# Graph layer: edge messages summed per node, grouped attention, MLP, layer norm

A Trainium2 kernel in Tile, and a series of changes to it. Each change is traced through the code, then its result is given.

The kernel walks 131072 edges in 128 blocks of 1024: GpSimd gathers source rows into `xs`, TensorE multiplies edge attributes by `we` into PSUM tiles `pe`, VectorE adds both into `msg`, and ScalarE applies Relu. `edge_sums` and `edge_place` then use one-hot matmuls to add the messages to the node chunks in `xT`. Between blocks, the `Work` streams interleave attention and dense layers for 16 chunks of 512 nodes, with TensorE kept in code order. Blocks below `NX` gather from `x` and add `be` by a matmul with `sel`; later blocks gather from `xb`, which already holds x plus `be`. Tile slots and generated semaphores order the engines, and a general path under `tc.If(wide > 0)` handles edge lists whose windows are too wide.

## The inputs

The reference program's inputs, by name, type and shape:

~~~text
x: float32 [8192, 256]
src: int32 [131072]
dst: int32 [131072]
edge_attr_64: float32 [131072, 64]
L0_gnn_w_e: float32 [64, 256]
L0_gnn_b_e: float32 [256]
L0_gnn_w1: float32 [256, 256]
L0_gnn_b1: float32 [256]
L0_gnn_w2: float32 [256, 256]
L0_gnn_b2: float32 [256]
L0_gnn_bn1_g: float32 [256]
L0_gnn_bn1_b: float32 [256]
L0_gnn_in_w: float32 [768, 256]
L0_gnn_in_b: float32 [768]
L0_gnn_out_w: float32 [256, 256]
L0_gnn_out_b: float32 [256]
L0_gnn_bn2_g: float32 [256]
L0_gnn_bn2_b: float32 [256]
L0_gnn_m_w1: float32 [256, 512]
L0_gnn_m_b1: float32 [512]
L0_gnn_m_w2: float32 [512, 256]
L0_gnn_m_b2: float32 [256]
L0_gnn_bn3_g: float32 [256]
L0_gnn_bn3_b: float32 [256]
~~~

## The kernel

This version passes the check below.

~~~python
from contextlib import ExitStack
import concourse.bass as bass
import concourse.tile as tile
from concourse import mybir
from concourse.bass import ds
from concourse.masks import make_identity
from concourse._compat import with_exitstack
FP = mybir.dt.float32
I32 = mybir.dt.int32
AF = mybir.ActivationFunctionType
ALU = mybir.AluOpType
AX = mybir.AxisListType
PSUM = bass.MemoryType.PSUM
DRAM = bass.MemoryType.DRAM
PE = mybir.EngineType.PE
P = 128
N, C, E, ED, H, NPG = 8192, 256, 131072, 64, 4, 32
DH = C // H
KC = C // P
BE = 1024
NB = E // BE
NH = 4
WN = P // NH
TJ = BE // NH // P
TB = NH * TJ
QR = 32
EQ = P // QR
NPB = N // NB
WB = 160
WL = 48
CH = 512
NCH = N // CH
BPC = NB // NCH
TN = CH // P
GT = P // NPG
NX = 20
ND = 2
NV = 26
TAIL = 104
AGG_ROWS = N + 2 * P
TE = 8
RS = 1.0 / (1.0 + 1e-5) ** 0.5
LN_EPS = 1e-5
REST = -1.0
VECS = ["b1", "b2", "bn1_g", "bn1_b", "in_b", "out_b", "bn2_g", "bn2_b", "m_b1", "m_b2", "bn3_g", "bn3_b"]
@with_exitstack
def gnn_kernel(ctx: ExitStack, tc: tile.TileContext, x, src, dst, edge_attr, w, out):
    nc = tc.nc
    const = ctx.enter_context(tc.tile_pool(name="const", bufs=1))
    dram = ctx.enter_context(tc.tile_pool(name="dram", bufs=1, space=DRAM))
    srcd = const.tile([P, ND * NH, TJ], I32, name="srcd")
    for b in range(ND):
        for m in range(EQ):
            (nc.sync, nc.scalar)[m % 2].dma_start(
                srcd[m * QR : (m + 1) * QR, b * NH : (b + 1) * NH, :],
                src[b * BE : (b + 1) * BE].rearrange("(g j r m) -> m r g j", j=TJ, r=QR, m=EQ)[m],
            )
    ident = const.tile([P, P], FP, name="ident")
    make_identity(nc, ident)
    iota_n = const.tile([P, WB], FP, name="iota_n")
    nc.gpsimd.iota(iota_n, pattern=[[1, WB]], base=0, channel_multiplier=0, allow_small_or_imprecise_dtypes=True)
    iota_p = const.tile([P, 1], FP, name="iota_p")
    nc.gpsimd.iota(iota_p, pattern=[[0, 1]], base=0, channel_multiplier=1, allow_small_or_imprecise_dtypes=True)
    eps_t = const.tile([P, 1], FP, name="eps_t")
    nc.vector.memset(eps_t, LN_EPS)
    sel = const.tile([P, P], FP, name="sel")
    nc.vector.memset(sel, 0.0)
    for h in range(2):
        nc.vector.memset(sel[h * ED : h * ED + 1, :], 1.0)
    xb = dram.tile([N, C], FP, name="xb")
    agg = dram.tile([AGG_ROWS, C], FP, name="agg")
    srci = const.tile([P, NB, TB], I32, name="srci")
    rel = const.tile([P, NB, TB], FP, name="rel")
    wrow = const.tile([P, NB], FP, name="wrow")
    width = const.tile([1, 1], I32, name="width")
    we = const.tile([P, C], FP, name="we")
    be = const.tile([P, C], FP, name="be")
    w1 = const.tile([P, KC, C], FP, name="w1")
    w2 = const.tile([P, KC, C], FP, name="w2")
    mw1 = const.tile([P, KC, 2 * C], FP, name="mw1")
    mw2 = const.tile([P, 2 * KC, C], FP, name="mw2")
    inT = const.tile([P, KC, 3 * C], FP, name="inT")
    outT = const.tile([P, KC, C], FP, name="outT")
    nrows = sum(w[v].shape[0] // P for v in VECS)
    vec = const.tile([P, nrows], FP, name="vec")
    col = {}
    r = 0
    for v in VECS:
        n = w[v].shape[0] // P
        col[v] = (r, n)
        r += n
    def v_(name, i=0, n=1):
        return vec[:, col[name][0] + i : col[name][0] + i + n]
    bd = const.tile([P, TN, H, GT, NPG], FP, name="bd")
    s1 = const.tile([P, KC], FP, name="s1")
    s2 = const.tile([P, KC], FP, name="s2")
    s3 = const.tile([P, KC], FP, name="s3")
    s12 = const.tile([P, KC], FP, name="s12")
    cA = const.tile([P, KC], FP, name="cA")
    c3 = const.tile([P, KC], FP, name="c3")
    fast = ExitStack()
    epool = fast.enter_context(tc.tile_pool(name="edge", bufs=1))
    npool = fast.enter_context(tc.tile_pool(name="node", bufs=1))
    pps = fast.enter_context(tc.tile_pool(name="fast_ps", bufs=1, space=PSUM))
    def bank():
        return pps.tile([P, CH], FP, name="at", tag="at", bufs=3)
    def bank2():
        return pps.tile([P, 2, CH], FP, name="pe", tag="pe", bufs=2)
    xs_of = {}
    def gather(b):
        xs = epool.tile([P, NH, TJ, C], FP, name="xs", tag="xs", bufs=4)
        for h in range(NH):
            for j in range(TJ):
                idx = srcd[:, b * NH + h, j : j + 1] if b < ND else srci[:, b, h * TJ + j : h * TJ + j + 1]
                nc.gpsimd.indirect_dma_start(
                    out=xs[:, h, j, :],
                    out_offset=None,
                    in_=x if b < NX else xb[:, :],
                    in_offset=bass.IndirectOffsetOnAxis(ap=idx, axis=0),
                )
        xs_of[b] = xs
    ea_of = {}
    def load_edges(b):
        ea = ea_of[b] = epool.tile([P, QR + NH * EQ * ED], FP, name="ea", tag="ea", bufs=2)
        for j in range(TJ):
            for i in range(ED // QR):
                p0, c0 = j * ED + i * QR, (1 - i) * QR
                nc.sync.dma_start(
                    ea[p0 : p0 + QR, c0 : c0 + NH * EQ * ED].rearrange("r (g d) -> r g d", g=NH),
                    edge_attr[b * BE : (b + 1) * BE, :].rearrange("(g j r m) d -> j r g (m d)", j=TJ, r=QR, m=EQ)[j],
                )
    gather(0)
    load_edges(0)
    gather(1)
    load_edges(1)
    eaT_of = {}
    def edge_transpose(b):
        ea = ea_of.pop(b)
        eaT = eaT_of[b] = epool.tile([P, NH * EQ, QR], FP, name="eaT", tag="eaT", bufs=2)
        nc.vector.transpose(eaT, ea[:, QR:].rearrange("p (g d) -> p g d", d=ED)[:, :, :QR])
    with tc.tile_pool(name="setup", bufs=1) as sp:
        srci_r = npool.tile([P, BE], I32, name="srci_r", tag="y")
        dsti_r = npool.tile([P, BE], I32, name="dsti_r", tag="h1")
        nc.sync.dma_start(srci_r, src.rearrange("(s e) -> s e", s=NB))
        nc.sync.dma_start(dsti_r, dst.rearrange("(s e) -> s e", s=NB))
        for h in range(2):
            nc.scalar.dma_start(we[h * ED : (h + 1) * ED, :], w["w_e"])
        nc.scalar.dma_start(be, w["b_e"][None, :].to_broadcast([P, C]))
        in_r = npool.tile([P, 3 * KC, C], FP, name="in_r", tag="m1")
        out_r = npool.tile([P, KC, C], FP, name="out_r", tag="vn")
        nc.scalar.dma_start(in_r, w["in_w"].rearrange("(o p) c -> p o c", p=P))
        vec_r = npool.tile([nrows, P], FP, name="vec_r", tag="pr")
        for v in VECS:
            r, n = col[v]
            nc.sync.dma_start(vec_r[r : r + n, :], w[v].rearrange("(r p) -> r p", p=P))
        nc.scalar.dma_start(out_r, w["out_w"].rearrange("(o p) c -> p o c", p=P))
        for b in range(2):
            edge_transpose(b)
            load_edges(b + 2)
        srcf = npool.tile([P, NH * TJ, EQ, QR], FP, name="srcf", tag="zT")
        nc.vector.tensor_copy(srcf, srci_r.rearrange("s (t r m) -> s t m r", r=QR, m=EQ))
        for h in range(NH):
            ps = bank()[:, : TJ * NB].rearrange("p (j s) -> p j s", j=TJ)
            for j in range(TJ):
                nc.tensor.transpose(ps[:, j, :], srcf[:, h * TJ + j].rearrange("s m r -> s (m r)"), ident)
            nc.vector.tensor_copy(srci[:, :, h * TJ : (h + 1) * TJ].rearrange("p s j -> p j s"), ps)
        nc.vector.memset(bd, 0.0)
        def turned(rows, cols, no):
            for o in range(no):
                ps = bank()[:, : KC * P].rearrange("p (k n) -> p k n", k=KC)
                for k in range(KC):
                    nc.tensor.transpose(ps[:, k, :], rows[:, o, k * P : (k + 1) * P], ident)
                nc.scalar.copy(cols[:, :, o * P : (o + 1) * P], ps)
        turned(in_r, inT, 3 * KC)
        ps = bank()[:, :nrows]
        nc.tensor.transpose(ps, vec_r, ident[:nrows, :nrows])
        nc.vector.tensor_copy(vec, ps)
        for s, g in ((s1, "bn1_g"), (s2, "bn2_g"), (s3, "bn3_g")):
            nc.vector.tensor_scalar(s, v_(g, 0, KC), RS, None, ALU.mult)
        nc.vector.tensor_add(s12, s1, s2)
        t1 = sp.tile([P, KC], FP, name="t1")
        t2 = sp.tile([P, KC], FP, name="t2")
        nc.vector.tensor_mul(t1, s1, v_("b2", 0, KC))
        nc.vector.tensor_mul(t2, s2, v_("out_b", 0, KC))
        nc.vector.tensor_add(t1, t1, v_("bn1_b", 0, KC))
        nc.vector.tensor_add(t2, t2, v_("bn2_b", 0, KC))
        nc.vector.tensor_add(cA, t1, t2)
        t3 = sp.tile([P, KC], FP, name="t3")
        nc.vector.tensor_mul(t3, s3, v_("m_b2", 0, KC))
        nc.vector.tensor_add(c3, t3, v_("bn3_b", 0, KC))
        turned(out_r, outT, KC)
        dstf = npool.tile([P, NH * TJ, EQ, QR], FP, name="dstf", tag="oT")
        nc.vector.tensor_copy(dstf, dsti_r.rearrange("s (t r m) -> s t m r", r=QR, m=EQ))
        dst3 = dstf.rearrange("s (h j) m r -> s h (j m r)", j=TJ)
        lo = sp.tile([P, NH], FP, name="lo")
        hi = sp.tile([P, NH], FP, name="hi")
        nc.vector.tensor_reduce(lo, dst3, AX.X, ALU.min)
        nc.vector.tensor_reduce(hi, dst3, AX.X, ALU.max)
        nc.vector.tensor_sub(dst3, dst3, lo[:, :, None].to_broadcast([P, NH, BE // NH]))
        for h in range(NH):
            ps = bank()[:, : TJ * NB].rearrange("p (j s) -> p j s", j=TJ)
            for j in range(TJ):
                nc.tensor.transpose(ps[:, j, :], dstf[:, h * TJ + j].rearrange("s m r -> s (m r)"), ident)
            nc.vector.tensor_copy(rel[:, :, h * TJ : (h + 1) * TJ].rearrange("p s j -> p j s"), ps)
        base = sp.tile([P, 1], FP, name="base")
        nc.vector.tensor_scalar(base, iota_p, float(NPB), float(-WL), ALU.mult, ALU.add)
        over = sp.tile([P, 3, NH], FP, name="over")
        nc.vector.tensor_sub(over[:, 0, :], hi, lo)
        nc.vector.tensor_scalar(over[:, 0, :], over[:, 0, :], float(WN - 1), None, ALU.subtract)
        nc.vector.tensor_scalar(lo, lo, base, None, ALU.subtract)
        nc.vector.tensor_scalar(over[:, 1, :], lo, -1.0, None, ALU.mult)
        nc.vector.tensor_scalar(over[:, 2, :], hi, base, float(WB - 1), ALU.subtract, ALU.subtract)
        worst = sp.tile([P, 1], FP, name="worst")
        nc.vector.tensor_reduce(worst, over.rearrange("p a h -> p (a h)"), AX.X, ALU.max)
        lo2 = npool.tile([P, NH, WN], FP, name="lo2", tag="qk")
        nc.vector.tensor_copy(lo2, lo[:, :, None].to_broadcast([P, NH, WN]))
        iota_w = sp.tile([P, 1], FP, name="iota_w")
        nc.vector.tensor_copy(iota_w, iota_p)
        for h in range(1, NH):
            step = sp.tile([P, 1], FP, name="step", tag="step", bufs=2)
            nc.vector.tensor_scalar(step, iota_p, float(h * WN), float(-WN), ALU.is_ge, ALU.mult)
            nc.vector.tensor_add(iota_w, iota_w, step)
        ps = bank()[:, : 2 * NB].rearrange("p (i s) -> p i s", i=2)
        nc.tensor.transpose(ps[:, 0, :], lo2.rearrange("p h n -> p (h n)"), ident)
        nc.tensor.transpose(ps[:, 1, :], worst.to_broadcast([P, P]), ident)
        nc.vector.tensor_scalar(wrow, ps[:, 0, :], iota_w, None, ALU.add)
        widthf = sp.tile([1, 1], FP, name="widthf")
        nc.vector.tensor_reduce(widthf, ps[0:1, 1, :], AX.X, ALU.max)
        nc.vector.tensor_scalar(widthf, widthf, 0.0, None, ALU.max)
        nc.vector.tensor_copy(width, widthf)
    def attention_front(n0, st, pool, bank):
        xn = st["xn"] = pool.tile([P, TN, C], FP, name="xn", tag="xn", bufs=4)
        nc.sync.dma_start(xn, x[ds(n0, CH), :].rearrange("(t p) c -> p t c", p=P))
        yield REST
        xT = st["xT"] = pool.tile([P, KC, CH], FP, name="xT", tag="xT", bufs=4)
        hA = st["hA"] = pool.tile([P, KC, CH], FP, name="hA", tag="hA", bufs=4)
        for k in range(KC):
            ps = bank()
            for t in range(TN):
                nc.tensor.transpose(ps[:, t * P : (t + 1) * P], xn[:, t, k * P : (k + 1) * P], ident)
            nc.scalar.copy(xT[:, k, :], ps)
            nc.scalar.activation(
                hA[:, k, :], xT[:, k, :], AF.Identity, scale=s12[:, k : k + 1], bias=cA[:, k : k + 1]
            )
        yield 0.9
        qk = st["qk"] = pool.tile([P, 2 * KC, CH], FP, name="qk", tag="qk")
        for o in range(2 * KC):
            ps = bank()
            for k in range(KC):
                nc.tensor.matmul(
                    ps, inT[:, k, o * P : (o + 1) * P], xT[:, k, :], start=(k == 0), stop=(k == KC - 1)
                )
            nc.scalar.activation(qk[:, o, :], ps, AF.Identity, bias=v_("in_b", o))
            st["front"] = o == 2 * KC - 1
            yield 1.7
    def attention_back(st, pool, bank, bank2):
        xT, hA, qk = st["xT"], st["hA"], st["qk"]
        vn = pool.tile([P, TN, C], FP, name="vn", tag="vn")
        for t0 in range(0, TN, 2):
            ps = bank()
            for t in range(t0, t0 + 2):
                for k in range(KC):
                    nc.tensor.matmul(
                        ps[:, (t - t0) * C : (t - t0 + 1) * C],
                        xT[:, k, t * P : (t + 1) * P],
                        inT[:, k, 2 * C :],
                        start=(k == 0),
                        stop=(k == KC - 1),
                    )
            nc.vector.tensor_copy(vn[:, t0 : t0 + 2, :].rearrange("p t c -> p (t c)"), ps)
            st["v"] = t0 + 2 == TN
            yield 1.7
        pr = pool.tile([P, TN, H, NPG], FP, name="pr", tag="pr")
        for hh in range(H // 2):
            two = bank2()
            for t in range(TN):
                for s in range(2):
                    a = t * P
                    nc.tensor.matmul(
                        two[:, s, a : a + P],
                        qk[s * DH : (s + 1) * DH, hh, a : a + P],
                        qk[s * DH : (s + 1) * DH, KC + hh, a : a + P],
                        start=True,
                        stop=True,
                    )
            two4 = two.rearrange("p s (t k) -> p s t k", t=TN)
            for g in range(GT):
                q = slice(g * NPG, (g + 1) * NPG)
                nc.scalar.copy(pr[q, :, 2 * hh : 2 * hh + 2, :].rearrange("p t s k -> p s t k"), two4[q, :, :, q])
        st["scores"] = True
        yield 1.8
        prf = pr.rearrange("p t h k -> p (t h k)")
        pr3 = pr.rearrange("p t h k -> p (t h) k")
        mx = pool.tile([P, TN * H], FP, name="mx", tag="mx")
        nc.vector.tensor_reduce(mx, pr3, AX.X, ALU.max)
        nc.vector.tensor_sub(pr3, pr3, mx[:, :, None].to_broadcast([P, TN * H, NPG]))
        nc.scalar.activation(prf, prf, AF.Exp, scale=1.0 / DH**0.5)
        yield 0.0
        sm = pool.tile([P, TN * H], FP, name="sm", tag="sm")
        nc.vector.tensor_reduce(sm, pr3, AX.X, ALU.add)
        nc.vector.reciprocal(sm, sm)
        nc.vector.tensor_mul(pr3, pr3, sm[:, :, None].to_broadcast([P, TN * H, NPG]))
        for g in range(GT):
            q = slice(g * NPG, (g + 1) * NPG)
            nc.vector.transpose(bd[q, :, :, g, :].rearrange("p t h q -> p (t h) q"), pr3[q])
        yield REST
        oT = pool.tile([P, KC, CH], FP, name="oT", tag="oT")
        for k in range(KC):
            ps = bank()
            for t in range(TN):
                for s in range(2):
                    h = 2 * k + s
                    nc.tensor.matmul(
                        ps[s * DH : (s + 1) * DH, t * P : (t + 1) * P],
                        vn[:, t, h * DH : (h + 1) * DH],
                        bd[:, t, h].rearrange("p g q -> p (g q)"),
                        start=True,
                        stop=True,
                    )
            nc.scalar.activation(oT[:, k, :], ps, AF.Identity, bias=v_("in_b", 2 * KC + k))
        yield 1.8
        for o in range(KC):
            ps = bank()
            for k in range(KC):
                nc.tensor.matmul(
                    ps, outT[:, k, o * P : (o + 1) * P], oT[:, k, :], start=(k == 0), stop=(k == KC - 1)
                )
            nc.vector.scalar_tensor_tensor(
                hA[:, o, :], ps, s2[:, o : o + 1], hA[:, o, :], op0=ALU.mult, op1=ALU.add
            )
            st["done"] = o == KC - 1
            yield 1.7
    def dense(n0, st, pool, bank, t_a=0, t_z=TN, own=("h1", "m1", "zT", "y", "")):
        assert st["done"]
        nt = t_z - t_a
        cs, ts, part = slice(t_a * P, t_z * P), slice(t_a, t_z), nt / TN
        xn, tT, hA = st["xn"][:, ts, :], st["xT"][:, :, cs], st["hA"][:, :, cs]
        def layer(wt, nk, o, act):
            ps = bank()[:, : nt * P]
            for k in range(nk):
                nc.tensor.matmul(
                    ps, wt[:, k, o * P : (o + 1) * P], act[:, k, :], start=(k == 0), stop=(k == nk - 1)
                )
            return ps
        h1 = pool.tile([P, KC, nt * P], FP, name="h1", tag=own[0])
        for o in range(KC):
            nc.scalar.activation(h1[:, o, :], layer(w1, KC, o, tT), AF.Relu, bias=v_("b1", o))
            yield 1.7 * part
        for o in range(KC):
            nc.vector.scalar_tensor_tensor(
                hA[:, o, :], layer(w2, KC, o, h1), s1[:, o : o + 1], hA[:, o, :], op0=ALU.mult, op1=ALU.add
            )
            yield 1.7 * part
        m1 = pool.tile([P, 2 * KC, nt * P], FP, name="m1", tag=own[1])
        for o in range(2 * KC):
            nc.scalar.activation(m1[:, o, :], layer(mw1, KC, o, hA), AF.Relu, bias=v_("m_b1", o))
            yield 1.7 * part
        zT = pool.tile([P, KC, nt * P], FP, name="zT", tag=own[2])
        for o in range(KC):
            nc.scalar.activation(
                zT[:, o, :], hA[:, o, :], AF.Identity, scale=s3[:, o : o + 1], bias=c3[:, o : o + 1]
            )
        for o in range(KC):
            nc.vector.scalar_tensor_tensor(
                zT[:, o, :], layer(mw2, 2 * KC, o, m1), s3[:, o : o + 1], zT[:, o, :], op0=ALU.mult, op1=ALU.add
            )
            yield 3.4 * part
        y = pool.tile([P, nt, C], FP, name="y", tag=own[3])
        st6 = pool.tile([P, TN, 6], FP, name="st", tag="st" + own[4])
        mv = pool.tile([P, TN, 2], FP, name="mv", tag="mv" + own[4])
        for t2 in range(0, nt, 2):
            n2 = min(2, nt - t2)
            ps = bank()[:, : n2 * C].rearrange("p (t c) -> p t c", t=n2)
            for t in range(n2):
                for k in range(KC):
                    nc.tensor.transpose(
                        ps[:, t, k * P : (k + 1) * P], zT[:, k, (t2 + t) * P : (t2 + t + 1) * P], ident
                    )
            nc.vector.tensor_add(y[:, t2 : t2 + n2, :], ps, xn[:, t2 : t2 + n2, :])
        for t in range(nt):
            nc.vector.bn_stats(st6[:, t, :], y[:, t, :])
            nc.vector.bn_aggr(mv[:, t, :], st6[:, t, :])
        rstd = pool.tile([P, TN], FP, name="rstd", tag="rstd" + own[4])
        nc.scalar.activation(rstd[:, :nt], mv[:, :nt, 1], AF.Sqrt, bias=eps_t)
        st["dense"] = t_z == TN
        yield 0.9 * part
        nc.vector.reciprocal(rstd[:, :nt], rstd[:, :nt])
        for t in range(nt):
            nc.vector.tensor_scalar(
                y[:, t, :], y[:, t, :], mv[:, t, 0:1], rstd[:, t : t + 1], ALU.subtract, ALU.mult
            )
        nc.sync.dma_start(out[ds(n0 + t_a * P, nt * P), :].rearrange("(t p) c -> p t c", p=P), y)
        yield 0.0
    chunk = [{} for _ in range(NCH)]
    pe_of, msg_of, oh_of, newest = {}, {}, {}, {}
    def edge_products(b):
        eaT = eaT_of.pop(b).rearrange("p (h m) r -> p h (m r)", h=NH)
        for h in range(0, NH, 2):
            pe = bank2().rearrange("p i (u c) -> p i u c", u=2)
            for u in range(2):
                for i in range(2):
                    rows = slice(i * ED, (i + 1) * ED)
                    nc.tensor.matmul(
                        pe[:, i, u, :], eaT[rows, h + u], we[rows, :],
                        start=(b >= NX or u == 0), stop=(b >= NX), skip_group_check=True,
                    )
            if b < NX:
                for u in range(2):
                    for i in range(2):
                        rows = slice(i * ED, (i + 1) * ED)
                        nc.tensor.matmul(
                            pe[:, i, u, :], sel[rows, :], be[rows, :], start=False, stop=True, skip_group_check=True
                        )
            pe_of[b, h] = pe
    def next_edges(b):
        if b < NB:
            edge_transpose(b)
        if b + 2 < NB:
            load_edges(b + 2)
    def edge_messages(b):
        xs = xs_of.pop(b)
        msg = msg_of[b] = epool.tile([P, NH, TJ, C], FP, name="msg", tag="msg", bufs=3)
        n = 2 if b < NB - 1 else 1
        for h in range(0, NH, 2):
            pe = pe_of.pop((b, h))
            for u in range(0, 2, n):
                hs = slice(h + u, h + u + n)
                nc.vector.tensor_add(
                    msg[:, hs].rearrange("p u i c -> p i u c"), pe[:, :, u : u + n, :],
                    xs[:, hs].rearrange("p u i c -> p i u c"),
                )
                nc.scalar.activation(msg[:, hs], msg[:, hs], AF.Relu)
    def edge_hot(b):
        oh = oh_of[b] = epool.tile([P, TB, WN], FP, name="oh", tag="oh", bufs=2)
        nc.vector.tensor_tensor(
            oh,
            iota_n[:, None, :WN].to_broadcast([P, TB, WN]),
            rel[:, b, :, None].to_broadcast([P, TB, WN]),
            ALU.is_equal,
        )
    def edge_sums(blocks):
        pw = pps.tile([P, 2, C], FP, name="pw", tag="pw", bufs=1)
        for i, b in enumerate(blocks):
            msg, oh = msg_of.pop(b), oh_of.pop(b)
            for j in range(TJ):
                for h in range(NH):
                    nc.tensor.matmul(
                        pw[h * WN : (h + 1) * WN, i, :], oh[:, h * TJ + j, :], msg[:, h, j, :],
                        start=(j == 0), stop=(j == TJ - 1), skip_group_check=True,
                    )
        n = len(blocks)
        ws = epool.tile([P, 2, C], FP, name="ws", tag="ws", bufs=2)
        newest["ws"] = nc.scalar.copy(ws[:, :n], pw[:, :n]).ins
        oh2 = epool.tile([P, 2, WB], FP, name="oh2", tag="oh2")
        for i, b in enumerate(blocks):
            nc.vector.tensor_scalar(oh2[:, i, :], iota_n, wrow[:, b : b + 1], None, ALU.is_equal)
        return blocks, ws, oh2
    def edge_place(blocks, ws, oh2):
        l2 = pps.tile([P, KC, C], FP, name="l2", tag="pw", bufs=1)
        last = len(blocks) - 1
        for i in range(last + 1):
            for k in range(KC):
                nc.tensor.matmul(
                    l2[:, k, i * NPB : i * NPB + WB], ws[:, i, k * P : (k + 1) * P], oh2[:, i, :],
                    start=(i == 0 and k == 0), stop=(i == last), skip_group_check=True,
                )
        n = blocks[0] * NPB - WL
        end = n + last * NPB + WB
        for c in range(max(n, 0) // CH, (min(end, N) - 1) // CH + 1):
            assert chunk[c]["v"]
            a, z = max(n, c * CH), min(end, (c + 1) * CH)
            xT = chunk[c]["xT"][:, :, a - c * CH : z - c * CH]
            newest["xT"] = nc.vector.tensor_add(xT, l2[:, :, a - n : z - n], xT).ins
    xp_of = {}
    steps = [[("m1", 0, 2), ("y", 2, 1)], [("h1", 3, 1), ("zT", 4, 1)], [("m1", 5, 2), ("y", 7, 1)],
             [("h1", 8, 1), ("zT", 9, 1)], [("m1", 10, 2), ("y", 12, 1)], [("h1", 13, 1), ("zT", 14, 1)],
             [("y", 15, 1)]]
    def rows(ap, c, n):
        return ap[c * CH : (c + n) * CH, :].rearrange("(p t) c -> p t c", p=P)
    def copy_load(i):
        for tag, c, n in steps[i] if i < len(steps) else []:
            xp = xp_of[c] = npool.tile([P, n * TN, C], FP, name="xp", tag=tag)
            nc.sync.dma_start(xp, rows(x, c, n))
    def copy_store(i):
        for _, c, n in steps[i] if 0 <= i < len(steps) else []:
            xp = xp_of.pop(c)
            nc.vector.tensor_add(xp, xp, be[:, None, :].to_broadcast([P, n * TN, C]))
            nc.sync.dma_start(rows(xb, c, n), xp)
    class Work:
        def __init__(self, n):
            self.streams = [[] for _ in range(n)]
            self.rest, self.turn, self.owed = [0] * n, 0, 0.0
            self.at, self.placed_at = [0.0] * n, 0.0
        def add(self, stream, ready, gen):
            self.streams[stream].append((ready, gen))
        def may(self, i):
            s = self.streams[i]
            return s and not self.rest[i] and s[0][0]()
        def run(self, us):
            self.owed += us
            n = len(self.streams)
            self.rest = [max(r - 1, 0) for r in self.rest]
            while self.owed > 0:
                turns = [i % n for i in range(self.turn, self.turn + n)]
                i = next((i for i in turns if self.may(i)), None)
                if i is None:
                    break
                t = next(self.streams[i][0][1], None)
                if t is None:
                    self.streams[i].pop(0)
                elif t == REST:
                    self.rest[i] = 2
                else:
                    self.owed -= t
                    self.turn = (i + 1) % n
            self.owed = min(self.owed, 2.0)
        def step(self, t, until):
            n = len(self.streams)
            for i in [k % n for k in range(self.turn, self.turn + n)]:
                while self.streams[i] and self.streams[i][0][0]() and t >= self.at[i]:
                    d = next(self.streams[i][0][1], None)
                    if d is None:
                        self.streams[i].pop(0)
                        self.at[i] = max(self.at[i], self.placed_at)
                    elif d == REST:
                        self.at[i] = t + 6.0
                    elif d > 0:
                        t += d
                        self.at[i], self.turn = t + 0.5, (i + 1) % n
                        return t
            later = [a for a, q in zip(self.at, self.streams) if q and q[0][0]() and a > t]
            return min([until, *later])
        def finish(self):
            while any(self.streams):
                self.run(1e9)
    BACK, FRONT, DENSE, DENSE2 = range(4)
    work = Work(4)
    PER = 5.1
    PER_X = 4.2
    OTHER = ("vn", "qk", "oT", "pr", "o")
    placed = -1
    with tc.manual_schedule(engines={PE}):
        def last_of(c, t_z=TN):
            return min((c * CH + t_z * P - 1 + WL) // NPB, NB - 1)
        def summed(c, t_z=TN):
            last = last_of(c, t_z)
            return lambda: placed >= last and chunk[c].get("done") and not xp_of and b > 2
        for c in range(NCH):
            st, before, same = chunk[c], chunk[c - 1], chunk[c - 4]
            front = attention_front(c * CH, st, npool, bank)
            if c < 2:
                next(front)
                next(front)
            work.add(
                FRONT,
                lambda c=c, b=before, s=same: (c < 1 or b.get("scores"))
                and (c < 4 or s.get("dense")),
                front,
            )
            work.add(BACK, lambda s=st: s.get("front"), attention_back(st, npool, bank, bank2))
            if c < NCH - 2:
                work.add(DENSE, summed(c), dense(c * CH, st, npool, bank))
        for i, c, t_a, t_z in (
            (DENSE2, NCH - 2, 0, 2), (DENSE, NCH - 2, 2, 4), (DENSE2, NCH - 1, 0, 2), (DENSE, NCH - 1, 2, 3),
            (DENSE2, NCH - 1, 3, 4),
        ):
            d = dense(c * CH, chunk[c], npool, bank, t_a, t_z, *([OTHER] if i == DENSE2 else []))
            ready = summed(c, t_z)
            if i == DENSE2:
                ready = lambda r=ready: r() and chunk[NCH - 1].get("done")
            work.add(i, ready, d)
        early = ExitStack()
        early.enter_context(tc.manual_schedule(engines={mybir.EngineType.DVE, mybir.EngineType.Activation}))
        sums, waiting = None, []
        b = 0
        while b < TAIL:
            if b == NV:
                early.close()
            blocks, per = range(b, b + 2), 2 * (PER_X if b < NX else PER)
            for i in blocks:
                if i + 2 < NB:
                    gather(i + 2)
                if 4 <= i < 8:
                    wt, name = ((w1, "w1"), (w2, "w2"), (mw1, "m_w1"), (mw2, "m_w2"))[i - 4]
                    nc.sync.dma_start(wt, w[name].rearrange("(k p) m -> p k m", p=P))
            edge_products(b)
            next_edges(b + 2)
            edge_messages(b)
            if waiting:
                sums = edge_sums(waiting)
            waiting = list(blocks)
            edge_products(b + 1)
            next_edges(b + 3)
            edge_messages(b + 1)
            work.run(0.3 * per)
            copy_store(b // 2 - 1)
            copy_load(b // 2)
            if sums:
                edge_place(*sums)
                placed, sums = sums[0][-1], None
            work.run(0.2 * per)
            for i in blocks:
                edge_hot(i)
            work.run(0.5 * per)
            b += 2
        came = [11.5 + 10.06 * (i + 1) for i in range(NB)]
        t, p, m, s, l = came[b - 2] + 20, b, b, b - 2, b - 2
        added = dict((i, came[i] + 2.0) for i in range(b))
        summed_at, bank_free = {}, t
        work.at = [t] * len(work.streams)
        while l < NB:
            times = [1e9] * 4
            if l < s:
                times[0] = summed_at[l] + 1.5
            elif s < m:
                times[1] = max(added[s] + 1.2, bank_free)
            if p < NB and m == p:
                times[2] = added[p - 1]
            if m < p:
                times[3] = came[m]
            if t >= times[0]:
                edge_place(*sums)
                placed = l
                t += 0.75
                bank_free = work.placed_at = t + 0.7
                l += 1
            elif t >= times[1]:
                sums = edge_sums([s])
                t += 1.2
                summed_at[s] = t
                s += 1
            elif t >= times[2]:
                if p + 2 < NB:
                    gather(p + 2)
                edge_products(p)
                next_edges(p + 2)
                edge_hot(p)
                t += 2.1
                p += 1
            elif t >= times[3]:
                with ExitStack() as behind:
                    for i in newest.values():
                        behind.enter_context(tc.issue_after(i))
                    edge_messages(m)
                added[m] = max(t, came[m], added[m - 1] + 0.5) + 2.0
                m += 1
            else:
                t = work.step(t, min(times))
        work.finish()
    fast.close()
    wide = nc.values_load(width[0:1, 0:1])
    with tc.If(wide > 0):
        with tc.tile_pool(name="gen", bufs=1) as pool, tc.tile_pool(name="gen_ps", bufs=1, space=PSUM) as ps_pool:
            iota_g = pool.tile([P, P], FP, name="iota_g")
            nc.vector.tensor_copy(iota_g, iota_n[:, :P])
            before = pool.tile([P, P], FP, name="before")
            nc.vector.tensor_scalar(before, iota_g, iota_p, None, ALU.is_lt)
            spare = pool.tile([P, 1], FP, name="spare")
            nc.vector.tensor_scalar(spare, iota_p, float(AGG_ROWS - P), None, ALU.add)
            zeros = pool.tile([P, C], FP, name="zeros")
            nc.vector.memset(zeros, 0.0)
            nc.sync.dma_start(
                agg.rearrange("(p r) c -> p r c", p=P), zeros[:, None, :].to_broadcast([P, AGG_ROWS // P, C])
            )
            with tc.For_i(0, E, P * TE) as e0:
                ea = pool.tile([P, TE, ED], FP, name="gea")
                nc.sync.dma_start(ea, edge_attr[ds(e0, P * TE), :].rearrange("(p j) d -> p j d", j=TE))
                si = pool.tile([P, TE], I32, name="gsi")
                nc.sync.dma_start(si, src[ds(e0, P * TE)].rearrange("(p j) -> p j", j=TE))
                di = pool.tile([P, TE], I32, name="gdi")
                nc.sync.dma_start(di, dst[ds(e0, P * TE)].rearrange("(p j) -> p j", j=TE))
                df = pool.tile([P, TE], FP, name="gdf")
                nc.vector.tensor_copy(df, di)
                xs = pool.tile([P, TE, C], FP, name="gxs")
                for j in range(TE):
                    nc.gpsimd.indirect_dma_start(
                        out=xs[:, j, :],
                        out_offset=None,
                        in_=xb[:, :],
                        in_offset=bass.IndirectOffsetOnAxis(ap=si[:, j : j + 1], axis=0),
                    )
                for j in range(TE):
                    tp = ps_pool.tile([ED, P], FP, name="gtp", bufs=1)
                    nc.tensor.transpose(tp, ea[:, j, :], ident)
                    et = pool.tile([ED, P], FP, name="get", bufs=2)
                    nc.scalar.copy(et, tp)
                    pe = ps_pool.tile([P, C], FP, name="gpe", bufs=2)
                    nc.tensor.matmul(pe, et, we[:ED, :], start=True, stop=True)
                    msg = pool.tile([P, C], FP, name="gmsg", bufs=2)
                    nc.vector.tensor_add(msg, pe, xs[:, j, :])
                    nc.scalar.activation(msg, msg, AF.Relu)
                    d = df[:, j : j + 1]
                    pt = ps_pool.tile([P, P], FP, name="gpt", bufs=1)
                    nc.tensor.transpose(pt, d.to_broadcast([P, P]), ident)
                    same = pool.tile([P, P], FP, name="gsame", bufs=2)
                    nc.vector.tensor_scalar(same, pt, d, None, ALU.is_equal)
                    pw = ps_pool.tile([P, C], FP, name="gpw", bufs=2)
                    nc.tensor.matmul(pw, same, msg, start=True, stop=True)
                    ws = pool.tile([P, C], FP, name="gws", bufs=2)
                    nc.vector.tensor_copy(ws, pw)
                    dup = pool.tile([P, 4], FP, name="gdup", bufs=2)
                    scr = pool.tile([P, P], FP, name="gscr", bufs=2)
                    nc.vector.scalar_tensor_tensor(
                        scr, same, 1.0, before, op0=ALU.mult, op1=ALU.mult, accum_out=dup[:, 0:1]
                    )
                    nc.vector.tensor_scalar(dup[:, 1:2], dup[:, 0:1], 0.0, None, ALU.is_gt)
                    nc.vector.tensor_sub(dup[:, 2:3], spare, d)
                    nc.vector.tensor_mul(dup[:, 3:4], dup[:, 1:2], dup[:, 2:3])
                    wi = pool.tile([P, 1], I32, name="gwi", bufs=2)
                    nc.vector.tensor_add(wi, dup[:, 3:4], d)
                    nc.gpsimd.indirect_dma_start(
                        out=agg[:, :],
                        out_offset=bass.IndirectOffsetOnAxis(ap=wi[:, :1], axis=0),
                        in_=ws,
                        in_offset=None,
                        compute_op=ALU.add,
                    )
        with tc.tile_pool(name="gfin", bufs=1) as pool, tc.tile_pool(name="gfin_ps", bufs=1, space=PSUM) as ps_pool:
            def gbank():
                return ps_pool.tile([P, CH], FP, name="gat", tag="gat", bufs=4)
            def gbank2():
                return ps_pool.tile([P, 2, CH], FP, name="gat2", tag="gat2", bufs=2)
            with tc.For_i(0, N, CH) as n0:
                st = {}
                for _ in attention_front(n0, st, pool, gbank):
                    pass
                for _ in attention_back(st, pool, gbank, gbank2):
                    pass
                tn = pool.tile([P, TN, C], FP, name="tn")
                nc.sync.dma_start(tn, agg[ds(n0, CH), :].rearrange("(t p) c -> p t c", p=P))
                for k in range(KC):
                    ps = gbank()
                    for t in range(TN):
                        nc.tensor.transpose(ps[:, t * P : (t + 1) * P], tn[:, t, k * P : (k + 1) * P], ident)
                    nc.vector.tensor_add(st["xT"][:, k, :], ps, st["xT"][:, k, :])
                for _ in dense(n0, st, pool, gbank):
                    pass
_WEIGHTS = ["w_e", "b_e", "w1", "b1", "w2", "b2", "bn1_g", "bn1_b", "in_w", "in_b", "out_w", "out_b",
            "bn2_g", "bn2_b", "m_w1", "m_b1", "m_w2", "m_b2", "bn3_g", "bn3_b"]
_INS = ["x", "src", "dst", "edge_attr_64"] + [f"L0_gnn_{n}" for n in _WEIGHTS]
def kernel(**inputs):
    import numpy as _np
    import concourse.bacc as _bacc
    from concourse.bass_utils import run_bass_kernel_spmd as _run
    nc = _bacc.Bacc("TRN2", target_bir_lowering=False, num_devices=1)
    arrays, args = {}, {}
    for name in _INS:
        a = _np.ascontiguousarray(inputs[name])
        arrays[f"in_{name}_dram"] = a
        args[name] = nc.dram_tensor(
            f"in_{name}_dram", a.shape, mybir.dt.from_np(a.dtype), kind="ExternalInput"
        ).ap()
    out = nc.dram_tensor("out_0_dram", (N, C), FP, kind="ExternalOutput").ap()
    with tile.TileContext(nc) as tc:
        gnn_kernel(
            tc, args["x"], args["src"], args["dst"], args["edge_attr_64"],
            {n: args[f"L0_gnn_{n}"] for n in _WEIGHTS}, out,
        )
    r = _run(nc, [arrays], core_ids=[0])
    return r.results[0]["out_0_dram"]
~~~

## The check

Each version is built for the chip and then run in the instruction-level simulator with its race detector on. The run must end, and the outputs must be finite and agree with the reference within bounds. A version can fail by a data race (a PSUM bank conflict among them), a semaphore race, a deadlock, NaN or inf, wrong values, a read of memory that it has not written, or a refusal by the build. The simulator fills memory that was never written with NaN and refuses most reads of bytes that still belong to an earlier tile. Tile gives a tile its slot at its first write; tiles of one tag take their slots in the order in which the code first writes them, while other ready work may be reordered; a deadlock over slots is found when the kernel is built.

## Change 1, to the kernel above

~~~diff
--- before.py
+++ after.py
@@ -41,6 +41,8 @@
 TE = 8
 RS = 1.0 / (1.0 + 1e-5) ** 0.5
 LN_EPS = 1e-5
+RB = 8
+R0 = 31
 REST = -1.0
 VECS = ["b1", "b2", "bn1_g", "bn1_b", "in_b", "out_b", "bn2_g", "bn2_b", "m_b1", "m_b2", "bn3_g", "bn3_b"]
 @with_exitstack
@@ -70,6 +72,7 @@
     xb = dram.tile([N, C], FP, name="xb")
     agg = dram.tile([AGG_ROWS, C], FP, name="agg")
     srci = const.tile([P, NB, TB], I32, name="srci")
+    srcr = const.tile([len(range(R0, NB, RB)), P], I32, name="srcr")
     rel = const.tile([P, NB, TB], FP, name="rel")
     wrow = const.tile([P, NB], FP, name="wrow")
     width = const.tile([1, 1], I32, name="width")
@@ -107,10 +110,27 @@
     def bank2():
         return pps.tile([P, 2, CH], FP, name="pe", tag="pe", bufs=2)
     xs_of = {}
+    xr_of = {}
+    by_row = range(R0, NB, RB)
+    def load_rows(b):
+        i = next((i for i, q in enumerate(by_row) if b < q), None)
+        if i is None or b < by_row[i] - RB:
+            return
+        if i not in xr_of:
+            xr_of[i] = epool.tile([P, C], FP, name="xr", tag="xr", bufs=2)
+        n = P // RB
+        e0 = (b - by_row[i] + RB) * n
+        _, rows = nc.values_load_multi_w_load_instructions(
+            srcr[i : i + 1, e0 : e0 + n], engines=(mybir.EngineType.SP,), min_val=0, max_val=N - 1,
+            skip_runtime_bounds_check_because="indices of nodes",
+        )
+        for e, row in enumerate(rows, e0):
+            p = e % EQ * QR + e // EQ
+            nc.sync.dma_start(xr_of[i][p : p + 1, :], (x if b < NX else xb)[ds(row, 1), :])
     def gather(b):
         xs = epool.tile([P, NH, TJ, C], FP, name="xs", tag="xs", bufs=4)
         for h in range(NH):
-            for j in range(TJ):
+            for j in range(TJ - (b in by_row and h == NH - 1)):
                 idx = srcd[:, b * NH + h, j : j + 1] if b < ND else srci[:, b, h * TJ + j : h * TJ + j + 1]
                 nc.gpsimd.indirect_dma_start(
                     out=xs[:, h, j, :],
@@ -157,6 +177,7 @@
         for b in range(2):
             edge_transpose(b)
             load_edges(b + 2)
+        nc.sync.dma_start(srcr, src.rearrange("(s e) -> s e", e=BE)[R0::RB, BE - P :])
         srcf = npool.tile([P, NH * TJ, EQ, QR], FP, name="srcf", tag="zT")
         nc.vector.tensor_copy(srcf, srci_r.rearrange("s (t r m) -> s t m r", r=QR, m=EQ))
         for h in range(NH):
@@ -417,6 +438,7 @@
             edge_transpose(b)
         if b + 2 < NB:
             load_edges(b + 2)
+        load_rows(b)
     def edge_messages(b):
         xs = xs_of.pop(b)
         msg = msg_of[b] = epool.tile([P, NH, TJ, C], FP, name="msg", tag="msg", bufs=3)
@@ -425,10 +447,17 @@
             pe = pe_of.pop((b, h))
             for u in range(0, 2, n):
                 hs = slice(h + u, h + u + n)
-                nc.vector.tensor_add(
-                    msg[:, hs].rearrange("p u i c -> p i u c"), pe[:, :, u : u + n, :],
-                    xs[:, hs].rearrange("p u i c -> p i u c"),
-                )
+                if b in by_row and hs.stop == NH:
+                    xr = xr_of.pop(by_row.index(b))
+                    nc.vector.tensor_add(msg[:, hs, 0, :], pe[:, 0, u : u + n, :], xs[:, hs, 0, :])
+                    if n > 1:
+                        nc.vector.tensor_add(msg[:, h + u, 1, :], pe[:, 1, u, :], xs[:, h + u, 1, :])
+                    nc.vector.tensor_add(msg[:, NH - 1, 1, :], pe[:, 1, 1, :], xr)
+                else:
+                    nc.vector.tensor_add(
+                        msg[:, hs].rearrange("p u i c -> p i u c"), pe[:, :, u : u + n, :],
+                        xs[:, hs].rearrange("p u i c -> p i u c"),
+                    )
                 nc.scalar.activation(msg[:, hs], msg[:, hs], AF.Relu)
     def edge_hot(b):
         oh = oh_of[b] = epool.tile([P, TB, WN], FP, name="oh", tag="oh", bufs=2)
~~~

For every eighth block from 31 on, the last 128 source rows are fetched by single-row register-addressed DMAs into `xr` instead of by `gather`'s last indirect DMA, and `edge_messages` adds them from there. Two things are to be checked: whether each `xr` row holds the edge that its partition has in `srci`'s order, and whether the eight `load_rows` calls fill `xr` before its block's `edge_messages`.

`srcr` has 13 rows, for blocks 31, 39, up to 127, each holding its block's last 128 edges. `srcf` is rearranged by `"s (t r m) -> s t m r"`, so in group t = 7 edge e = 4r + m moves to position 32m + r, and the transpose makes that the partition in `srci`. `p = e % EQ * QR + e // EQ` is the same number, and t = 7 is the h = 3, j = 1 that `gather` omits. Every call that loads rows has b of at least 23, past `NX`, so rows come from `xb`, last stored at b = 14, and `edge_products` adds no `be` there.

For block 31 the accepted b are 23 to 30, 16 rows each: 128. The main loop reaches `next_edges(30)` at b = 28 and `edge_messages(31)` at b = 30. In the tail `edge_messages(m)` needs m < p, so the step that called `next_edges(m - 1)` is past. The add of `xr` waits on those row writes, and `xs[:, 3, 1]` goes unread. A third `xr` is first written by `load_rows(39)`, which the code reaches at b = 36, after the first one's reader at b = 30, so two slots suffice.

Verdict: it passes the check.

Result: the version passed the check.

## Change 2, on top of change 1

~~~diff
--- before.py
+++ after.py
@@ -42,7 +42,7 @@
 RS = 1.0 / (1.0 + 1e-5) ** 0.5
 LN_EPS = 1e-5
 RB = 8
-R0 = 31
+R0 = 8
 REST = -1.0
 VECS = ["b1", "b2", "bn1_g", "bn1_b", "in_b", "out_b", "bn2_g", "bn2_b", "m_b1", "m_b2", "bn3_g", "bn3_b"]
 @with_exitstack
~~~

The first block whose last 128 source rows come through `load_rows` moves from 31 to 8, so `by_row` becomes 8, 16, up to 120. Two things are to be checked: whether the calls from `next_edges` write all 128 rows of `xr` for block 8, and whether each `xr` is read from whichever of `x` and `xb` matches the bias `edge_products` applies to its block.

`load_rows(b)` runs only inside `next_edges`, and the main loop calls `next_edges(b + 2)` and `next_edges(b + 3)` starting from b = 0. The first value `load_rows` ever sees is therefore 2. For `by_row[0]` = 8 the window is b = 0 to 7, with `e0 = (b - by_row[i] + RB) * n` and n = 16. The calls for 2 to 7 fetch e = 32 to 127, which is 96 rows. Rows e = 0 to 31 belong to b = 0 and 1, which no call passes.

By `p = e % EQ * QR + e // EQ` the missing partitions are 0–7, 32–39, 64–71 and 96–103. This is the first `xr` tile, so nothing has filled its slot before. At b = 8, `nc.vector.tensor_add(msg[:, NH - 1, 1, :], pe[:, 1, 1, :], xr)` reads all 128 partitions, 32 of them unwritten.

The source is chosen by the calling b. Blocks 8 and 16 read `x` and get `be`. Block 24 takes 64 rows from `x` in calls 16 to 19 although `edge_products(24)` adds no `be`: a second fault, but block 8 is read first.

Verdict: it reads memory that it has not written, or goes out of bounds.

Result: the version read memory that it had not written, or went out of bounds.

~~~text
RuntimeError: Attempt to read data for sbuf tensor xr_456 (id: 72) accessed memory that's partially uninitialized
~~~

## Change 3, to the kernel above

~~~diff
--- before.py
+++ after.py
@@ -65,8 +65,8 @@
     nc.vector.memset(eps_t, LN_EPS)
     sel = const.tile([P, P], FP, name="sel")
     nc.vector.memset(sel, 0.0)
-    for h in range(2):
-        nc.vector.memset(sel[h * ED : h * ED + 1, :], 1.0)
+    for h in range(NH):
+        nc.vector.memset(sel[h * QR : h * QR + 1, :], 1.0)
     xb = dram.tile([N, C], FP, name="xb")
     agg = dram.tile([AGG_ROWS, C], FP, name="agg")
     srci = const.tile([P, NB, TB], I32, name="srci")
~~~

The rows of `sel` set to one become partitions 0, 32, 64 and 96 instead of 0 and 64. Two things are to be checked: whether the four one-row memsets start at partitions the engine can address and follow the zero memset, and whether the `sel[rows, :]` by `be[rows, :]` matmul in `edge_products` adds `be` exactly once to each message.

The loop now runs h = 0 to 3 and writes `sel[h * QR : h * QR + 1, :]`, partitions 0, 32, 64 and 96. Each is the first partition of a 32-partition quadrant. `nc.vector.memset(sel, 0.0)` covers the same tile earlier on the same engine, and the overlap orders the ones after the zeros. This place holds: `sel` ends with four rows of one.

In `edge_products`, `rows = slice(i * ED, (i + 1) * ED)` is partitions 0–63 for i = 0 and 64–127 for i = 1. The matmul of `sel[rows, :]` and `be[rows, :]` sums over those 64 partitions, and `be` holds the same broadcast bias on every partition. Partitions 0 and 32 fall in the first half, 64 and 96 in the second, so each sum is 2·`be`.

That matmul has `start=False`, so it adds onto the edge product. For b < `NX`, which is blocks 0 to 19, `gather` reads plain `x`, so each message becomes Relu of x plus the edge product plus twice the bias. The node sums of those 20480 edges are wrong.

Verdict: it gives wrong values.

Result: the version gave wrong values.

~~~text
output 0 (8192, 256): relative error 2.634e-02 (under 2e-2 is asked for); farthest at (323, 86): 2.0682969093322754 for 2.46307110786438
~~~

## Change 4, on top of change 1

This one passes the check and is taken as given; a later change starts from it.

~~~diff
--- before.py
+++ after.py
@@ -118,10 +118,9 @@
             return
         if i not in xr_of:
             xr_of[i] = epool.tile([P, C], FP, name="xr", tag="xr", bufs=2)
-        n = P // RB
-        e0 = (b - by_row[i] + RB) * n
+        e0, e1 = ((b - by_row[i] + RB + k) * P // RB for k in range(2))
         _, rows = nc.values_load_multi_w_load_instructions(
-            srcr[i : i + 1, e0 : e0 + n], engines=(mybir.EngineType.SP,), min_val=0, max_val=N - 1,
+            srcr[i : i + 1, e0:e1], engines=(mybir.EngineType.SP,), min_val=0, max_val=N - 1,
             skip_runtime_bounds_check_because="indices of nodes",
         )
         for e, row in enumerate(rows, e0):
@@ -130,7 +129,7 @@
     def gather(b):
         xs = epool.tile([P, NH, TJ, C], FP, name="xs", tag="xs", bufs=4)
         for h in range(NH):
-            for j in range(TJ - (b in by_row and h == NH - 1)):
+            for j in range(TJ):
                 idx = srcd[:, b * NH + h, j : j + 1] if b < ND else srci[:, b, h * TJ + j : h * TJ + j + 1]
                 nc.gpsimd.indirect_dma_start(
                     out=xs[:, h, j, :],
@@ -632,7 +631,7 @@
                 edge_hot(i)
             work.run(0.5 * per)
             b += 2
-        came = [11.5 + 10.06 * (i + 1) for i in range(NB)]
+        came = [11.5 + 1.2575 * ((i + 1) * TB - sum(q <= i for q in by_row)) for i in range(NB)]
         t, p, m, s, l = came[b - 2] + 20, b, b, b - 2, b - 2
         added = dict((i, came[i] + 2.0) for i in range(b))
         summed_at, bank_free = {}, t
~~~

## Change 5, to the kernel above

~~~diff
--- before.py
+++ after.py
@@ -40,6 +40,7 @@
 AGG_ROWS = N + 2 * P
 TE = 8
 RS = 1.0 / (1.0 + 1e-5) ** 0.5
+RSQ = 0x5F3759DF - (1 << 22) - (1 << 31)
 LN_EPS = 1e-5
 REST = -1.0
 VECS = ["b1", "b2", "bn1_g", "bn1_b", "in_b", "out_b", "bn2_g", "bn2_b", "m_b1", "m_b2", "bn3_g", "bn3_b"]
@@ -330,6 +331,17 @@
             )
             st["done"] = o == KC - 1
             yield 1.7
+    def rsqrt(r, var, pool, own):
+        b = pool.tile([P, 2, TN], FP, name="half", tag="half" + own)
+        t = b[:, 1, : r.shape[1]]
+        b = b[:, 0, : r.shape[1]]
+        nc.vector.tensor_scalar(b, var, LN_EPS, 0.5, ALU.add, ALU.mult)
+        nc.vector.tensor_scalar(r.bitcast(I32), b.bitcast(I32), 1, None, ALU.arith_shift_right)
+        nc.vector.tensor_scalar(r.bitcast(I32), r.bitcast(I32), -1.0, float(RSQ), ALU.mult, ALU.add)
+        for _ in range(3):
+            nc.vector.tensor_mul(t, r, r)
+            nc.vector.tensor_mul(t, t, b)
+            nc.vector.scalar_tensor_tensor(r, t, 1.5, r, op0=ALU.subtract, op1=ALU.mult)
     def dense(n0, st, pool, bank, t_a=0, t_z=TN, own=("h1", "m1", "zT", "y", "")):
         assert st["done"]
         nt = t_z - t_a
@@ -381,10 +393,13 @@
             nc.vector.bn_stats(st6[:, t, :], y[:, t, :])
             nc.vector.bn_aggr(mv[:, t, :], st6[:, t, :])
         rstd = pool.tile([P, TN], FP, name="rstd", tag="rstd" + own[4])
-        nc.scalar.activation(rstd[:, :nt], mv[:, :nt, 1], AF.Sqrt, bias=eps_t)
+        if nt == TN:
+            rsqrt(rstd[:, :nt], mv[:, :nt, 1], pool, own[4])
+        else:
+            nc.scalar.activation(rstd[:, :nt], mv[:, :nt, 1], AF.Sqrt, bias=eps_t)
+            nc.vector.reciprocal(rstd[:, :nt], rstd[:, :nt])
         st["dense"] = t_z == TN
         yield 0.9 * part
-        nc.vector.reciprocal(rstd[:, :nt], rstd[:, :nt])
         for t in range(nt):
             nc.vector.tensor_scalar(
                 y[:, t, :], y[:, t, :], mv[:, t, 0:1], rstd[:, t : t + 1], ALU.subtract, ALU.mult
~~~

For full chunks, `dense` replaces the Sqrt activation and reciprocal with a bit-pattern seed and three Newton steps on VectorE; partial chunks keep the old pair, now before the yield. Two things are to be checked: whether the int32 seed built from `RSQ` stays in range and ends positive after three steps, and whether `rstd` holds the reciprocal root on both branches when `y` is scaled.

`b` is (var + 1e-5)/2, positive, so its bits shifted right by one lie between 0 and 1069547520. `RSQ` is 1597463007 − 4194304 − 2147483648 = −554214945. The next operation gives `RSQ` minus the shifted bits, between −1623762465 and −554214945, inside int32. The Trainium skill's page "VectorE: DVE Perf Modes" states FP32 arithmetic for integers; each rounding is at most 64 units near 2^30, about 1e-5 of a seed already off by a few per cent. Subtracting 2^22 accounts for the halved argument, and subtracting 2^31 sets the sign bit, so the seed is negative. Each step computes (r²b − 1.5)·r, Newton's step with the sign flipped. Three flips end positive, and the error falls from about 3e-2 to fp32 level.

For nt = 4, `rsqrt` writes `rstd` before the yield. For nt of 1 or 2, the Sqrt with `bias=eps_t` is followed by `nc.vector.reciprocal` in the same branch. The old reciprocal after the yield is gone, so neither branch inverts twice. The scaling of `y` reads the reciprocal root either way.

Verdict: it passes the check.

Result: the version passed the check.

## Change 6, on top of change 4

~~~diff
--- before.py
+++ after.py
@@ -129,7 +129,7 @@
     def gather(b):
         xs = epool.tile([P, NH, TJ, C], FP, name="xs", tag="xs", bufs=4)
         for h in range(NH):
-            for j in range(TJ):
+            for j in range(TJ - (b in by_row and h == NH - 1)):
                 idx = srcd[:, b * NH + h, j : j + 1] if b < ND else srci[:, b, h * TJ + j : h * TJ + j + 1]
                 nc.gpsimd.indirect_dma_start(
                     out=xs[:, h, j, :],
@@ -446,17 +446,10 @@
             pe = pe_of.pop((b, h))
             for u in range(0, 2, n):
                 hs = slice(h + u, h + u + n)
-                if b in by_row and hs.stop == NH:
-                    xr = xr_of.pop(by_row.index(b))
-                    nc.vector.tensor_add(msg[:, hs, 0, :], pe[:, 0, u : u + n, :], xs[:, hs, 0, :])
-                    if n > 1:
-                        nc.vector.tensor_add(msg[:, h + u, 1, :], pe[:, 1, u, :], xs[:, h + u, 1, :])
-                    nc.vector.tensor_add(msg[:, NH - 1, 1, :], pe[:, 1, 1, :], xr)
-                else:
-                    nc.vector.tensor_add(
-                        msg[:, hs].rearrange("p u i c -> p i u c"), pe[:, :, u : u + n, :],
-                        xs[:, hs].rearrange("p u i c -> p i u c"),
-                    )
+                nc.vector.tensor_add(
+                    msg[:, hs].rearrange("p u i c -> p i u c"), pe[:, :, u : u + n, :],
+                    xs[:, hs].rearrange("p u i c -> p i u c"),
+                )
                 nc.scalar.activation(msg[:, hs], msg[:, hs], AF.Relu)
     def edge_hot(b):
         oh = oh_of[b] = epool.tile([P, TB, WN], FP, name="oh", tag="oh", bufs=2)
~~~

`gather` again omits the last indirect DMA of the `by_row` blocks, and `edge_messages` returns to one add over `xs` for every block, without reading `xr`. Two things are to be checked: whether the `xr` tiles that `load_rows` fills can rotate through their two slots without a reader, and whether every part of `xs` that `edge_messages` reads has been written for its block.

`xr_of[i]` gets a new tile for each of 13 indices, and nothing pops it now. The only accesses to such a tile are its 128 one-row DMAs in eight `load_rows` calls. Its slot is free once those are complete, and the third tile's first write comes at `load_rows(39)`, after the first tile's last call, `load_rows(30)`. Rotation through two slots holds without a reader.

`gather(31)` loops `range(TJ - (b in by_row and h == NH - 1))`, so for h = 3 only j = 0 is issued: seven indirect DMAs in place of eight. `xs[:, 3, 1, :]`, 1024 bytes per partition, is not written for block 31. `xs` has `bufs=4`, so this tile reuses an earlier block's slot, block 27's in rotation, and those bytes still belong to the earlier tile.

`edge_messages(31)` has n = 2, and at h = 2 its `hs` is 2 to 4. The single `nc.vector.tensor_add` reads `xs[:, hs]` with both j, including the unwritten part. Block 31 is the first of `by_row`, so the read is refused there; a chip would add that earlier block's rows to 128 messages.

Verdict: it reads memory that it has not written, or goes out of bounds.

Result: the version read memory that it had not written, or went out of bounds.

~~~text
RuntimeError: Attempt to read data for sbuf tensor xs_3314 (id: 294) accessed memory that's potentially conflicting with
  - xs_2806 (line 130, id: 267)
~~~
